# A change to a kernel

A Trainium2 kernel in raw Bass. Each change is traced through the code before it is run; then its result is given, and at the end why.

## The inputs

The reference program's inputs, by name, type and shape:

~~~text
x: float32 [8, 256, 256]
cond_2048: float32 [8, 512]
mask_BxSx1_fk1: float32 [8, 256, 1]
L0_cond_ln_g: float32 [256]
L0_cond_ln_b: float32 [256]
L0_cond_ada_w: float32 [768, 512]
L0_cond_ada_b: float32 [768]
L0_cond_in_proj_w: float32 [1024, 256]
L0_cond_conv_w: float32 [512, 4]
L0_cond_conv_b: float32 [512]
L0_cond_x_proj_w: float32 [96, 512]
L0_cond_dt_proj_w: float32 [512, 64]
L0_cond_dt_proj_b: float32 [512]
L0_cond_A_log: float32 [512, 16]
L0_cond_D_param: float32 [512]
L0_cond_out_proj_w: float32 [256, 512]
L1_cond_ln_w: float32 [256]
L1_cond_ln_b: float32 [256]
L1_cond_Wq: float32 [256, 256]
L1_cond_bq: float32 [256]
L1_cond_Wk: float32 [256, 256]
L1_cond_bk: float32 [256]
L1_cond_Wv: float32 [256, 256]
L1_cond_bv: float32 [256]
L1_cond_W_emb: float32 [512, 512]
L1_cond_b_emb: float32 [512]
L1_cond_ln2_w: float32 [256]
L1_cond_ln2_b: float32 [256]
L1_cond_W_out: float32 [256, 256]
L1_cond_b_out: float32 [256]
~~~

## The kernel

This version passes the check below. Parts that the changes do not touch are left out, as marked.

~~~python
from contextlib import ExitStack
import concourse.bass as bass
from concourse import mybir
F32 = mybir.dt.float32
BF16 = mybir.dt.bfloat16
ALU = mybir.AluOpType
ACT = mybir.ActivationFunctionType
AX = mybir.AxisListType
P = 128
NB, T, D, DI, N = 8, 256, 256, 512, 16
RANK, TAPS, HEADS = 64, 4, 8
DH = D // HEADS
KC = 512 // P
KD = D // P
DC = DI // P
TC = T // P
NQ = 4
UPC = N // NQ
U = DC * UPC
NU = NQ * T
EPS = 1e-5
BIG = 1e37
MASKED = 1e6
DBUF, XBUF = 10, 3
BEHIND = 5
THIRDS = (0, 64, 96)
SPLIT = THIRDS[-1] + 1
ONES_ROW = RANK + 2 * N
LAST_B = NB - 1
NROW = (4 * D + NB * T) // P
COLS = {}
_at = 0
for _name, _n in (("A_log", DC * N), ("conv_w", DC * TAPS), ("conv_b", DC), ("D_par", DC), ("ln_g", KD),
                  ("ln_b", KD), ("ada_b", 2 * KD), ("emb_b", 2 * KD), ("ln1_w", KD), ("ln1_b", KD), ("ln2_w", KD),
                  ("ln2_b", KD), ("mask", NB * TC),
                  ("bias_rows", 4 * D // P), ("mask_rows", NB * T // P)):
    COLS[_name] = (_at, _at + _n)
    _at += _n
NPAR = _at
FIRST, LAST = -26, NB * U + 26
def due(g, slot):
    b, at = divmod(g - slot, U)
    return b if at == 0 and 0 <= b < NB else None
def by_pool(g):
    return g % U in (1, 5, 9, 13) and g > 1
def pool_units(g):
    return sum(by_pool(i) for i in range(g))
def dve_units(g):
    return g - pool_units(g)
def summed_after(g):
    return g - 1 if g >= 1 and by_pool(g - 1) else None
def sums_until(g):
    return g + 2 if by_pool(g) else g if g >= 1 and by_pool(g - 1) else g + 1
def due_by(g, slot, by):
    if g == U + slot + by:
        return 1
    b = due(g, slot)
    return None if b == 1 else b
def due_soon(g, slot):
    if g == U + slot - 4:
        return 1
    b = due(g, slot)
    return None if b == 1 else b
def build(nc, a, out):
    ctx = ExitStack()
    with ctx:
        def sb(name, shape):
            return ctx.enter_context(nc.sbuf_tensor(name, shape, F32))
        def sbb(name, shape):
            return ctx.enter_context(nc.sbuf_tensor(name, shape, BF16))
        def ps(name, shape):
            return ctx.enter_context(nc.psum_tensor(name, shape, F32))
        def sem(name):
            return ctx.enter_context(nc.semaphore(name))
        par = sb("par", [P, NPAR])
        ident = sb("ident", [P, P])
        blockmask = sb("blockmask", [P, P])
        cT = sb("cT", [P, KC, NB])
        win = sb("win", [P, KD, 2 * DI])
        wxp = sb("wxp", [P, DC, RANK + 2 * N])
        wdt = sb("wdt", [ONES_ROW + 1, DI])
        wo = sb("wo", [P, DC, D])
        wqkvo = sb("wqkvo", [P, 4, KD, D])
        ones3 = sbb("ones3", [SPLIT, T])
        rows3 = sbb("rows3", [SPLIT, 4 * D + NB * T])
        parts = sbb("parts", [P, 3, NROW])
        rest = sb("rest", [P, NROW])
        gb8 = sb("gb8", [NB, D])
        gate8 = sb("gate8", [NB, D])
        gate = sb("gate", [P, 2, D])
        mods = sb("mods", [P, 4 * KD, NB])
        m0s, m0b = sb("m0s", [P, KD, NB]), sb("m0b", [P, KD, NB])
        m1s, m1b = sb("m1s", [P, KD, NB]), sb("m1b", [P, KD, NB])
        Aneg = sb("Aneg", [P, DC * N])
        mhalf = sb("mhalf", [P, TC])
        xg = sb("xg", [P, XBUF, TC, D])
        st0, mv0 = sb("st0", [P, TC, 6]), sb("mv0", [P, TC, 2])
        ve0, rs0, nb0 = sb("ve0", [P, TC]), sb("rs0", [P, TC]), sb("nb0", [P, TC])
        xhat = sb("xhat", [P, TC, D])
        xnT = sb("xnT", [P, KD, T])
        u = sb("u", [P, 2, DC, T])
        zs = sb("zs", [P, 2, TC, DI])
        xdbl = sb("xdbl", [ONES_ROW + 1, T])
        conv = sb("conv", [P, DC, T])
        vln = conv
        dt, dtu = sb("dt", [P, 2, DC, T]), sb("dtu", [P, 2, DC, T])
        Br, Cr = sb("Br", [P, N, T]), sb("Cr", [P, N, T])
        hs = sb("hs", [P, DBUF, NQ, T])
        yg = sb("yg", [P, DC, T])
        ygT = sb("ygT", [P, TC, DI])
        uD = sb("uD", [P, 2, T])
        x1 = sb("x1", [P, 2, TC, D])
        st1, mv1 = sb("st1", [P, TC, 6]), sb("mv1", [P, TC, 2])
        ve1, rs1, nb1 = sb("ve1", [P, TC]), sb("rs1", [P, TC]), sb("nb1", [P, TC])
        xh = sb("xh", [P, TC, D])
        xT = sb("xT", [P, KD, T])
        qmax, rq = sb("qmax", [P, TC, HEADS]), sb("rq", [P, TC, HEADS])
        qe = sb("qe", [P, TC, D])
        kmax, ksum, rk = sb("kmax", [P, KD]), sb("ksum", [P, KD]), sb("rk", [P, KD])
        ke = sb("ke", [P, KD, T])
        vm = sb("vm", [P, TC, D])
        qT, kT = sb("qT", [P, KD, T]), sb("kT", [P, TC, D])
        att = sb("att", [P, KD, P])
        yq = qe
        st2, mv2 = sb("st2", [P, TC, 6]), sb("mv2", [P, TC, 2])
        ve2, rs2, nb2 = sb("ve2", [P, TC]), sb("rs2", [P, TC]), sb("nb2", [P, TC])
        fin = sb("fin", [P, TC, D])
        gate_dram = nc.dram_tensor("gate_rows", (NB, D), F32, kind="Internal").ap()
        rows_dram = nc.dram_tensor("rows_split", (3, 4 * D + NB * T), BF16, kind="Internal").ap()
        bc_dram = nc.dram_tensor("bc_rows", (2, 2 * N, T), F32, kind="Internal").ap()
        ring = ps("ring", [P, 2, NQ, T])
        sums = ps("sums", [P, 2 * TC, P])
        YT, spare = sums[:, 0:TC, :], sums[:, TC:2 * TC, :]
        PX = ps("PX", [P, 2, T])
        PY = ps("PY", [P, 2, T])
        PZ = ps("PZ", [P, 2, T])
        staged = hs[:, 5:10].rearrange("p s n t -> p (s n t)")
        adaT = staged[:, 0:3 * KC * D].rearrange("p (k s e) -> p k s e", k=KC, s=3)
        embT = staged[:, 3 * KC * D:5 * KC * D].rearrange("p (k s e) -> p k s e", k=KC, s=2)
        s_ld_par = sem("ld_par")
        s_ld_ident = sem("ld_ident")
        s_ld_ada = sem("ld_ada")
        s_ld_emb = sem("ld_emb")
        s_ld_win2 = sem("ld_win2")
        s_ld_win = sem("ld_win")
        s_ld_w = sem("ld_w")
        s_ld_post = sem("ld_post")
        s_pool_const = sem("pool_const")
        s_sc_ready = sem("sc_ready")
        s_aexp_ready = sem("aexp_ready")
        s_aneg_ready = sem("aneg_ready")
        s_mod_mm = sem("mod_mm")
        s_mod_ready = sem("mod_ready")
        s_emb_mm = sem("emb_mm")
        s_emb_ready = sem("emb_ready")
        s_m0_ready = sem("m0_ready")
        s_gate8_ready = sem("gate8_ready")
        s_gate_stored = sem("gate_stored")
        s_split_step = sem("split_step")
        s_split_ready = sem("split_ready")
        s_split_stored = sem("split_stored")
        s_rows_ready = sem("rows_ready")
        s_st0_ready = sem("st0_ready")
        s_ve0_ready = sem("ve0_ready")
        s_rs0_ready = sem("rs0_ready")
        s_xhat_ready = sem("xhat_ready")
        s_xT_mm = sem("xT_mm")
        s_xn_ready = sem("xn_ready")
        s_xz_mm = sem("xz_mm")
        s_conv0_ready = sem("conv0_ready")
        s_tap_done = sem("tap_done")
        s_u_ready = sem("u_ready")
        s_z_ready = sem("z_ready")
        s_xp_mm = sem("xp_mm")
        s_xdbl_ready = sem("xdbl_ready")
        s_bc_stored = sem("bc_stored")
        s_dt_mm = sem("dt_mm")
        s_vpos_ready = sem("vpos_ready")
        s_vabs_ready = sem("vabs_ready")
        s_vexp_ready = sem("vexp_ready")
        s_vln_ready = sem("vln_ready")
        s_dt_sum = sem("dt_sum")
        s_dtu_ready = sem("dtu_ready")
        s_dt_ready = sem("dt_ready")
        s_da_ready = sem("da_ready")
        s_dbu_first = sem("dbu_first")
        s_dbu_ready = sem("dbu_ready")
        s_scan_done = sem("scan_done")
# ... lines 189 to 235 left out
        x_loaded = [sem(f"x_loaded{i}") for i in range(XBUF)]
        b_loaded, c_loaded = [sem(f"b_loaded{q}") for q in range(UPC)], [sem(f"c_loaded{q}") for q in range(UPC)]
        gate_loaded = [sem(f"gate_loaded{i}") for i in range(2)]
        s_out_stored = sem("out_stored")
# ... lines 240 to 248 left out
        s_last_stored = sem("last_stored")
        def pcol(name, lo=0, hi=None):
            s, e = COLS[name]
            return par[:, s + lo:(e if hi is None else s + hi)]
        def xz_bank(b, h):
            if b == 0:
                return (PX, PY, PZ, ring[:, 0, 0:2, :])[h]
            return (PX, PY, PX, PY)[h] if b == 1 else PX
        def y_bank(b):
            return ring[:, 0, 0:2, :] if b == LAST_B else PY
        def z_bank(b):
            return ring[:, 0, 2:4, :] if b == LAST_B else PZ
        def v_bank(b):
            return ring[:, 1, 0:2, :] if b == LAST_B else PY
        def k_bank(b):
            return ring[:, 1, 2:4, :] if b == LAST_B else PZ
        def last_half(c):
            return (y_bank(LAST_B), PX)[c][:, 0, :]
        def xT_of(b):
            return xnT if b == LAST_B else xT
        def xh_of(b):
            return xhat if b == LAST_B else xh
        def flat(bank):
            return bank.rearrange("p e t -> p (e t)")
        def over_batches(col):
            return col.unsqueeze(2).to_broadcast([P, col.shape[1], NB])
        block = ctx.enter_context(nc.Block())
        @block.sync
        def _(sp):
            def load_x(b):
                if b >= XBUF:
                    sp.wait_ge(s_x1_ready, b - XBUF + 1)
                sp.dma_start(xg[:, b % XBUF], a["x"][b].rearrange("(c p) d -> p c d", p=P)).then_inc(
                    x_loaded[b % XBUF], 16)
            def broadcast_b(b, q):
                if b >= 1:
                    sp.wait_ge(s_dbu_ready, U * b - UPC + q)
                sp.dma_start(Br[:, NQ * q:NQ * q + NQ],
                             bc_dram[b % 2, NQ * q:NQ * q + NQ].unsqueeze(0).to_broadcast([P, NQ, T])).then_inc(b_loaded[q], 16)
            def broadcast_c(b, q):
                if b >= 1:
                    last = U * b - UPC + q
                    if by_pool(last):
                        sp.wait_ge(s_hc_pool, pool_units(last + 1))
                    else:
                        sp.wait_ge(s_hc_dve, dve_units(last + 1))
                sp.dma_start(Cr[:, NQ * q:NQ * q + NQ],
                             bc_dram[b % 2, N + NQ * q:N + NQ * q + NQ].unsqueeze(0).to_broadcast([P, NQ, T])).then_inc(
                                 c_loaded[q], 16)
            def broadcast_bc(b):
# ... lines 299 to 301 left out
                if b == 0:
                    broadcast_b(b, 0)
                    for q in range(1, UPC):
                        broadcast_b(b, q)
                        broadcast_c(b, q - 1)
                    broadcast_c(b, UPC - 1)
                else:
                    for q in range(UPC):
                        broadcast_b(b, q)
                    for q in range(UPC):
                        broadcast_c(b, q)
            def load_gate(b):
                if b >= 2:
                    sp.wait_ge(s_gated, b - 1)
                sp.dma_start(gate[:, b % 2, :], gate_dram[b].unsqueeze(0).to_broadcast([P, D])).then_inc(
                    gate_loaded[b % 2], 16)
            def store(b):
                sp.wait_ge(s_fin_ready, b + 1)
                sp.dma_start(out[b].rearrange("(c p) d -> p c d", p=P), fin[:, :, :]).then_inc(s_out_stored, 16)
            def load_seg(tile, src, seg, n, sem):
                sp.dma_start(tile, src[:, seg:seg + n].rearrange("(k p) e -> p k e", p=P)).then_inc(sem, 16)
# ... lines 323 to 372 left out
        def _(pool):
# ... lines 374 to 386 left out
            def rstd(ready, b, mv, ve, rs, nb, ve_sem, rs_sem, nbp_sem):
                pool.wait_ge(ready, 2 * TC * (b + 1))
                nc.gpsimd.tensor_scalar(ve[:, :], mv[:, :, 1], EPS, None, ALU.add).then_inc(ve_sem, 1)
                pool.wait_ge(ve_sem, b + 1)
                nc.gpsimd.tensor_tensor(rs[:, :], ve[:, :], mhalf[:, :], ALU.pow).then_inc(rs_sem, 1)
                pool.wait_ge(rs_sem, 2 * b + 1)
                nc.gpsimd.tensor_tensor(nb[:, :], mv[:, :, 0], rs[:, :], ALU.mult).then_inc(nbp_sem, 1)
                pool.wait_ge(nbp_sem, b + 1)
                nc.gpsimd.tensor_scalar(nb[:, :], nb[:, :], -1.0, None, ALU.mult).then_inc(rs_sem, 1)
            def rstd0(b):
                if b >= 1:
                    pool.wait_ge(s_xhat_ready, TC * b)
                rstd(s_st0_ready, b, mv0, ve0, rs0, nb0, s_ve0_ready, s_rs0_ready, s_nbp0)
            def softplus_sum(b, h):
                pool.wait_ge(s_vln_ready, 2 * b + h + 1)
                half = slice(2 * h, 2 * h + 2)
                nc.gpsimd.tensor_tensor(dt[:, b % 2, half], dt[:, b % 2, half], vln[:, half], ALU.add).then_inc(
                    s_dt_sum, 1)
                pool.wait_ge(s_dt_sum, 2 * b + h + 1)
                nc.gpsimd.tensor_tensor(dtu[:, b % 2, half], dt[:, b % 2, half], u[:, b % 2, half],
                                        ALU.mult).then_inc(s_dtu_ready, 1)
                pool.wait_ge(s_dtu_ready, 2 * b + h + 1)
                nc.gpsimd.memset(dt[:, b % 2, half, 0:1], BIG).then_inc(s_dt_ready, 1)
            def softplus_0(b):
                if b >= 1:
                    softplus_sum(b, 0)
            def softplus_1(b):
                softplus_sum(b, 1)
            def inputs_of(b, i):
                g, dc, q = U * b + i, i // UPC, i % UPC
                if g == 0:
                    return
# ... lines 419 to 430 left out
            def states_times_c(b, i):
                g, q = U * b + i, i % UPC
                pool.wait_ge(s_scan_done, g + 1)
                if i < 2 * UPC:
                    pool.wait_ge(c_loaded[q], 16 * (b + 1))
                nc.gpsimd.tensor_tensor(hs[:, g % DBUF], hs[:, g % DBUF], Cr[:, NQ * q:NQ * q + NQ, :],
                                        ALU.mult).then_inc(s_hc_pool, 1)
            def residual(b):
                pool.wait_ge(s_gated, b + 1)
                nc.gpsimd.tensor_tensor(x1[:, b % 2], x1[:, b % 2], xg[:, b % XBUF], ALU.add).then_inc(s_x1_ready, 1)
            def rstd1(b):
                if b >= 1:
                    pool.wait_ge(s_xh_ready, TC * b)
                rstd(s_st1_ready, b, mv1, ve1, rs1, nb1, s_ve1_ready, s_rs1_ready, s_nbp1)
            def rstd2(b):
                if b >= 1:
                    pool.wait_ge(s_yh_ready, TC * b)
                rstd(s_st2_ready, b, mv2, ve2, rs2, nb2, s_ve2_ready, s_rs2_ready, s_nbp2)
            for g in range(FIRST, LAST):
                if 0 <= g < NB * U:
                    inputs_of(g // U, g % U)
                if 0 <= g - BEHIND < NB * U and by_pool(g - BEHIND):
                    states_times_c((g - BEHIND) // U, (g - BEHIND) % U)
                for slot, step in ((-17, rstd0), (-1, softplus_0), (3, softplus_1), (26, residual), (28, rstd1),
                                   (40, rstd2)):
                    b = due(g, slot)
                    if b is not None and not (b == LAST_B and slot > 20) and not (b == LAST_B - 1 and step is rstd2):
                        step(b)
            def last_rstd(c, mv, ve, rs, nb, st_sem, rs_sem):
                pool.wait_ge(st_sem, 4 * c + 4)
                nc.gpsimd.tensor_tensor(rs[:, c:c + 1], ve[:, c:c + 1], mhalf[:, c:c + 1], ALU.pow).then_inc(rs_sem, 1)
                pool.wait_ge(rs_sem, 2 * c + 1)
                nc.gpsimd.tensor_tensor(nb[:, c:c + 1], mv[:, c, 0:1], rs[:, c:c + 1], ALU.mult).then_inc(rs_sem, 1)
# ... lines 464 to 471 left out
        def _(act):
            def setup():
                act.wait_ge(s_ld_par, 32)
                nc.scalar.activation(cT[:, :, :], cT[:, :, :], ACT.Silu).then_inc(s_sc_ready, 1)
                nc.scalar.activation(Aneg[:, :], pcol("A_log"), ACT.Exp).then_inc(s_aexp_ready, 1)
            def normalize(dst, src, rs, nb, ready, cs=range(TC)):
                for c in cs:
                    nc.scalar.activation(dst[:, c, :], src[:, c, :], ACT.Identity, bias=nb[:, c:c + 1],
                                         scale=rs[:, c:c + 1]).then_inc(ready, 1)
            def normalize0(b):
                act.wait_ge(s_rs0_ready, 2 * b + 2)
                if b >= 1:
                    act.wait_ge(s_xT_mm, b)
                normalize(xhat, xg[:, b % XBUF], rs0, nb0, s_xhat_ready)
            def modulated(b):
                act.wait_ge(s_xT_mm, b + 1)
                if b == 0:
                    act.wait_ge(s_m0_ready, 2 * KD)
                for k in range(KD):
                    nc.scalar.activation(xnT[:, k, :], PX[:, k, :], ACT.Identity, bias=m0b[:, k, b:b + 1],
                                         scale=m0s[:, k, b:b + 1]).then_inc(s_xn_ready, 1)
            def conv_last_tap(b, h):
                act.wait_ge(s_xz_mm, 4 * b + h + 1)
                if b >= 1:
                    act.wait_ge(s_dt_sum, 2 * b - 1 + h)
                for e in range(2):
                    dc = 2 * h + e
                    nc.scalar.activation(conv[:, dc, :], xz_bank(b, h)[:, e, :], ACT.Identity, bias=pcol("conv_b", dc, dc + 1),
                                         scale=pcol("conv_w", TAPS * dc + 3, TAPS * dc + 4)).then_inc(s_conv0_ready, 1)
            def copy_z(b):
                if b == 0:
                    return
                act.wait_ge(s_xz_mm, 4 * b + 3)
                if b >= 2:
                    act.wait_ge(s_ygT_ready, DC * (b - 1))
                nc.scalar.activation(zs[:, b % 2, 0, :], flat(xz_bank(b, 2)), ACT.Copy).then_inc(s_z_ready, 1)
            def silu_z_first(b):
                if b == 0:
                    act.wait_ge(s_xz_mm, 3)
                    nc.scalar.activation(zs[:, 0, 0, :], flat(PZ), ACT.Silu).then_inc(s_z_ready, 2)
                else:
                    act.wait_ge(s_z_ready, 3 * b + 1)
                    nc.scalar.activation(zs[:, b % 2, 0, :], zs[:, b % 2, 0, :], ACT.Silu).then_inc(s_z_ready, 1)
            def silu_z_second(b):
                act.wait_ge(s_xz_mm, 4 * b + 4)
                nc.scalar.activation(zs[:, b % 2, 1, :], flat(xz_bank(b, 3)), ACT.Silu).then_inc(s_z_ready, 1)
            def silu_u(b):
                act.wait_ge(s_tap_done, 3 * DC * (b + 1))
                if b >= 2:
                    act.wait_ge(s_uD_ready, DC * (b - 1))
                nc.scalar.activation(u[:, b % 2], conv[:, :, :], ACT.Silu).then_inc(s_u_ready, 1)
            def copy_xdbl(b):
                act.wait_ge(s_xp_mm, b + 1)
                if b >= 1:
                    act.wait_ge(s_bc_stored, 16 * b)
                nc.scalar.activation(xdbl[0:ONES_ROW, :], PX[0:ONES_ROW, 0, :], ACT.Copy).then_inc(s_xdbl_ready, 1)
            def softplus_parts(b, h):
                half = slice(2 * h, 2 * h + 2)
                act.wait_ge(s_dt_mm, 2 * b + h + 1)
                if b >= 2:
                    act.wait_ge(s_da_ready, U * (b - 1))
                    act.wait_ge(s_dtu_ready, 2 * (b - 1))
                nc.scalar.activation(dt[:, b % 2, half], PX[:, :, :], ACT.Relu).then_inc(s_vpos_ready, 1)
                act.wait_ge(s_u_ready, b + 1)
                nc.scalar.activation(vln[:, half], PX[:, :, :], ACT.Abs).then_inc(s_vabs_ready, 1)
                if (b, h) != (0, 1):
                    softplus_log(b, h)
            def softplus_log(b, h):
                half = slice(2 * h, 2 * h + 2)
                act.wait_ge(s_vabs_ready, 2 * b + h + 1)
                nc.scalar.activation(vln[:, half], vln[:, half], ACT.Exp, scale=-1.0).then_inc(s_vexp_ready, 1)
                act.wait_ge(s_vexp_ready, 2 * b + h + 1)
                nc.scalar.activation(vln[:, half], vln[:, half], ACT.Ln, bias=1.0).then_inc(s_vln_ready, 1)
            def skip_term(b, dc):
                if DC * b + dc >= 2:
                    act.wait_ge(s_uD_added, DC * b + dc - 1)
                nc.scalar.activation(uD[:, dc % 2, :], u[:, b % 2, dc, :], ACT.Copy,
                                     scale=pcol("D_par", dc, dc + 1)).then_inc(s_uD_ready, 1)
            def decays(b, i):
                g, dc, q = U * b + i, i // UPC, i % UPC
                if i % (U // 2) == 0:
                    act.wait_ge(s_dt_ready, 2 * b + i // (U // 2) + 1)
                if g == 0:
                    act.wait_ge(s_aneg_ready, 1)
                if g >= 2:
                    if by_pool(g - 2):
                        act.wait_ge(s_scan_done, g - 1)
                    else:
                        act.wait_ge(s_hc_dve, dve_units(g - 1))
                for j in range(NQ):
# ... lines 562 to 565 left out
            def copy_yg(b):
                for h, bank in ((0, z_bank(b)), (1, y_bank(b))):
                    act.wait_ge(s_yback_mm, 2 * b + h + 1)
                    if b >= 1:
                        act.wait_ge(s_out_mm, b)
                    nc.scalar.activation(yg[:, 2 * h:2 * h + 2, :], bank[:, :, :], ACT.Copy).then_inc(s_yg_ready, 1)
            def normalize1(b):
                act.wait_ge(s_rs1_ready, 2 * b + 2)
                if b >= 1:
                    act.wait_ge(s_yT_mm, b)
                normalize(xh, x1[:, b % 2], rs1, nb1, s_xh_ready)
            def normalize2(b):
                act.wait_ge(s_rs2_ready, 2 * b + 2)
                act.wait_ge(s_x1T_mm, b + 1)
                normalize(xh, yq, rs2, nb2, s_yh_ready)
            def norm1(b):
                act.wait_ge(s_x1T_mm, b + 1)
                if 1 <= b < LAST_B:
                    act.wait_ge(s_o_mm, b)
                for k in range(KD):
                    nc.scalar.activation(xT_of(b)[:, k, :], z_bank(b)[:, k, :], ACT.Identity, bias=pcol("ln1_b", k, k + 1),
                                         scale=pcol("ln1_w", k, k + 1)).then_inc(s_xT_ready, 1)
            def exp_q(b):
                act.wait_ge(s_qsub_ready, b + 1)
                nc.scalar.activation(qe[:, :, :], qe[:, :, :], ACT.Exp).then_inc(s_qe_ready, 1)
            def exp_k(b):
                act.wait_ge(s_kmax_ready, b + 1)
                for k in range(KD):
                    nc.scalar.activation(ke[:, k, :], k_bank(b)[:, k, :], ACT.Exp, bias=kmax[:, k:k + 1],
                                         accum_out=ksum[:, k:k + 1]).then_inc(s_ke_ready, 1)
            def mask_v(b):
                act.wait_ge(s_v_mm, b + 1)
                for c in range(TC):
                    nc.scalar.activation(vm[:, c, :], v_bank(b)[:, c, :], ACT.Copy,
                                         scale=pcol("mask", TC * b + c, TC * b + c + 1)).then_inc(s_v_ready, 1)
            def copy_qT(b):
                act.wait_ge(s_qT_mm, b + 1)
                nc.scalar.activation(qT[:, :, :], z_bank(b)[:, :, :], ACT.Copy).then_inc(s_qT_ready, 1)
            def copy_kT(b):
                act.wait_ge(s_kT_mm, b + 1)
                nc.scalar.activation(kT[:, :, :], PY[:, :, :], ACT.Copy).then_inc(s_kT_ready, 1)
            def silu_h(b):
                act.wait_ge(s_yT_mm, b + 1)
                act.wait_ge(s_emb_ready, 1 + 3 * KD)
                for k in range(KD):
                    nc.scalar.activation(xT_of(b)[:, k, :], z_bank(b)[:, k, :], ACT.Silu, bias=m1b[:, k, b:b + 1],
                                         scale=m1s[:, k, b:b + 1]).then_inc(s_hT_ready, 1)
            def last_normalize1(c):
                act.wait_ge(s_last_rs1, 2 * c + 2)
                normalize(xhat, x1[:, LAST_B % 2], rs1, nb1, s_xh_ready, (c,))
            def last_normalize2(c):
                act.wait_ge(s_last_rs2, 2 * c + 2)
                act.wait_ge(s_x1T_mm, NB)
                normalize(xhat, yq, rs2, nb2, s_yh_ready, (c,))
            def last_yg(dcs, bank):
                n = len(dcs)
                act.wait_ge(s_last_yback, dcs[-1] + 1)
                act.wait_ge(s_out_mm, LAST_B)
                nc.scalar.activation(yg[:, dcs[0]:dcs[0] + n, :], bank[:, 0:n, :], ACT.Copy).then_inc(s_last_yg, n)
            def last_copy_kT():
                act.wait_ge(s_kT_mm, NB)
                nc.scalar.activation(kT[:, :, :], PX[:, :, :], ACT.Copy).then_inc(s_kT_ready, 1)
# ... lines 628 to 645 left out
            def conv_last_tap_0(b):
                conv_last_tap(b, 0)
            def conv_last_tap_1(b):
                conv_last_tap(b, 1)
            def softplus_parts_0(b):
                softplus_parts(b, 0)
            def softplus_parts_1(b):
                softplus_parts(b, 1)
# ... lines 654 to 666 left out
            for g in range(FIRST, NB * U):
                if 0 <= g < NB * U:
                    decays(g // U, g % U)
                for dc in range(DC):
                    b = due(g, UPC * dc - 2)
                    if b is not None:
                        skip_term(b, dc)
                if g == LAST_B * U + 14:
                    last_yg((2,), PX)
                for slot, step in ((-17, normalize0), (-16, modulated), (-15, conv_last_tap_0), (-14, conv_last_tap_1),
                                   (-11, copy_z), (-6, copy_xdbl), (-5, softplus_parts_0), (-3, softplus_parts_1),
                                   (19, copy_yg), (25, normalize1), (26, norm1), (30, exp_q), (30, exp_k), (31, mask_v), (32, copy_qT),
                                   (33, copy_kT), (38, normalize2)):
                    late = 1 if step in (conv_last_tap_0, conv_last_tap_1) else 0
                    b = due_soon(g, slot) if step is normalize0 else due_by(g, slot, late)
                    if b is not None:
                        step(b)
                if g == 1:
                    softplus_log(0, 1)
                if g == LAST_B * U + 13:
                    last_yg((0, 1), PX)
                if (g + 9) % U == 0 and 0 <= (g + 9) // U < NB + 3:
                    silus((g + 9) // U)
            last_steps()
        @block.vector
        def _(dve):
            V = nc.vector
            def stats(b, src, st, mv, ready):
                for c in range(TC):
                    V.bn_stats(st[:, c, :], src[:, c, :]).then_inc(ready, 1)
                for c in range(TC):
                    dve.wait_ge(ready, 2 * TC * b + TC)
                    V.bn_aggr(mv[:, c, :], st[:, c, :]).then_inc(ready, 1)
            def stats0(b):
                dve.wait_ge(x_loaded[b % XBUF], 16 * (b // XBUF + 1))
                if b >= 1:
                    dve.wait_ge(s_ve0_ready, b)
                stats(b, xg[:, b % XBUF], st0, mv0, s_st0_ready)
            def conv_taps(b, h):
                dve.wait_ge(s_conv0_ready, DC * b + 2 * h + 2)
                for s in range(1, TAPS):
                    for e in range(2):
                        dc = 2 * h + e
                        if s > 1:
                            dve.wait_ge(s_tap_done, 3 * DC * b + 6 * h + 2 * (s - 2) + e + 1)
                        w = pcol("conv_w", TAPS * dc + 3 - s, TAPS * dc + 4 - s)
                        V.scalar_tensor_tensor(conv[:, dc, s:], xz_bank(b, h)[:, e, 0:T - s], w, conv[:, dc, s:], ALU.mult,
                                               ALU.add).then_inc(s_tap_done, 1)
            def first_inputs():
                dve.wait_ge(s_vln_ready, 1)
                V.tensor_tensor(dt[:, 0, 0:2], dt[:, 0, 0:2], vln[:, 0:2], ALU.add).then_inc(s_dt_sum, 1)
                dve.wait_ge(s_dt_sum, 1)
                V.tensor_tensor(dtu[:, 0, 0:2], dt[:, 0, 0:2], u[:, 0, 0:2], ALU.mult).then_inc(s_dtu_ready, 1)
                dve.wait_ge(s_dtu_ready, 1)
                V.memset(dt[:, 0, 0:2, 0:1], BIG).then_inc(s_dt_ready, 1)
                dve.wait_ge(b_loaded[0], 16)
                V.tensor_tensor(hs[:, 0], dtu[:, 0, 0, :].unsqueeze(1).to_broadcast([P, NQ, T]), Br[:, 0:NQ, :],
                                ALU.mult).then_inc(s_dbu_first, 1)
            def scan_unit(b, i):
                g = U * b + i
                q = i % UPC
                dve.wait_ge(s_da_ready, g + 1)
                if g == 0:
                    dve.wait_ge(s_dbu_first, 1)
                else:
                    dve.wait_ge(s_dbu_ready, g)
                driven = hs[:, g % DBUF].rearrange("p n t -> p (n t)")
                decays = ring[:, g % 2].rearrange("p n t -> p (n t)")
                V.tensor_tensor_scan(driven if by_pool(g) else decays, decays, driven, 0.0, ALU.mult, ALU.add).then_inc(
                    s_scan_done, 1)
                if by_pool(g):
                    return
                dve.wait_ge(s_scan_done, g + 1)
                if i < 2 * UPC:
                    dve.wait_ge(c_loaded[q], 16 * (b + 1))
                V.tensor_tensor(hs[:, g % DBUF], ring[:, g % 2], Cr[:, NQ * q:NQ * q + NQ, :], ALU.mult).then_inc(s_hc_dve, 1)
            def gate_y(b, dc):
                dve.wait_ge(s_y_acc, U * b + UPC * (dc + 1))
                dve.wait_ge(s_z_ready, 3 * b + 3)
                if b >= 1:
                    dve.wait_ge(s_yback_mm, 2 * b)
                V.tensor_tensor(ygT[:, :, P * dc:P * dc + P], YT[:, :, :], zs[:, b % 2, :, P * dc:P * dc + P],
                                ALU.mult).then_inc(s_ygT_ready, 1)
            def gate_x(b):
                dve.wait_ge(s_out_mm, b + 1)
                dve.wait_ge(gate_loaded[b % 2], 16 * (b // 2 + 1))
                if b >= 2:
                    dve.wait_ge(s_fin_ready, b - 1)
                V.tensor_tensor(x1[:, b % 2], PY[:, :, :], gate[:, b % 2, :].unsqueeze(1).to_broadcast([P, TC, D]),
                                ALU.mult).then_inc(s_gated, 1)
            def stats1(b):
                dve.wait_ge(s_x1_ready, b + 1)
                stats(b, x1[:, b % 2], st1, mv1, s_st1_ready)
# ... lines 760 to 778 left out
            def sum_k(b):
                dve.wait_ge(s_ke_ready, KD * (b + 1))
                V.reciprocal(rk[:, :], ksum[:, :]).then_inc(s_krec_ready, 1)
            def head_blocks(b):
                dve.wait_ge(s_att_mm, b + 1)
                dve.wait_ge(s_krec_ready, b + 1)
                for k in range(KD):
                    V.scalar_tensor_tensor(att[:, k, :], k_bank(b)[:, 0, P * k:P * k + P], rk[:, k:k + 1], blockmask[:, :],
                                           ALU.mult, ALU.mult).then_inc(s_att_ready, 1)
                if b == LAST_B:
                    dve.wait_ge(s_last_heads, 1)
                sums_q = v_bank(b)[:, 0, 0:TC * HEADS] if b == LAST_B else PZ[:, 1, 0:TC * HEADS]
                V.reciprocal(rq[:, :, :].rearrange("p c h -> p (c h)"), sums_q).then_inc(s_qrec_ready, 1)
            def normalize_q(b):
                dve.wait_ge(s_y_mm, b + 1)
                dve.wait_ge(s_qrec_ready, b + 1)
                dve.wait_ge(s_qT_mm, b + 1)
                V.tensor_tensor(yq[:, :, :].rearrange("p c (h e) -> p (c h) e", h=HEADS),
                                PY[:, :, :].rearrange("p c (h e) -> p (c h) e", h=HEADS),
                                rq[:, :, :].rearrange("p c h -> p (c h)").unsqueeze(2).to_broadcast(
                                    [P, TC * HEADS, DH]), ALU.mult).then_inc(s_yq_ready, 1)
            def stats2(b):
                dve.wait_ge(s_yq_ready, b + 1)
                stats(b, yq, st2, mv2, s_st2_ready)
            def finish(b):
                dve.wait_ge(s_o_mm, b + 1)
                if b >= 1:
                    dve.wait_ge(s_out_stored, 16 * b)
                V.tensor_tensor(fin[:, :, :], PY[:, :, :], x1[:, b % 2], ALU.add).then_inc(s_fin_ready, 1)
# ... lines 808 to 836 left out
            def setup_gate8():
                dve.wait_ge(s_emb_mm, 2)
                V.tensor_tensor(gate8[:, :], PZ[0:NB, 1, :], gb8[:, :], ALU.add).then_inc(s_gate8_ready, 1)
# ... lines 840 to 852 left out
            def last_moments(c, st, mv, ve, src, st_sem):
                V.bn_stats(st[:, c, :], src[:, c, :]).then_inc(st_sem, 1)
                dve.wait_ge(st_sem, 4 * c + 1)
                V.bn_aggr(mv[:, c, :], st[:, c, :]).then_inc(st_sem, 1)
                dve.wait_ge(st_sem, 4 * c + 2)
                V.tensor_scalar(ve[:, c:c + 1], mv[:, c, 1:2], EPS, None, ALU.add).then_inc(st_sem, 1)
                V.tensor_scalar(mv[:, c, 0:1], mv[:, c, 0:1], -1.0, None, ALU.mult).then_inc(st_sem, 1)
            def last_x1(c):
                b, i = LAST_B, LAST_B % 2
# ... lines 862 to 883 left out
            def last_finish(c):
                i = LAST_B % 2
                dve.wait_ge(s_o_mm, LAST_B + c + 1)
                V.tensor_tensor(x1[:, i, c], last_half(c), x1[:, i, c], ALU.add).then_inc(s_last_out, 1)
# ... lines 888 to 902 left out
            def conv_taps_0(b):
                conv_taps(b, 0)
            def conv_taps_1(b):
                conv_taps(b, 1)
            for g in range(FIRST, NB * U):
# ... lines 908 to 911 left out
                for dc in range(DC):
                    b = due(g, UPC * (dc + 1))
                    if b is not None:
                        gate_y(b, dc)
                for slot, step in ((-25, stats0), (-16, conv_taps_0), (-14, conv_taps_1), (21, gate_x),
                                   (22, stats1), (27, max_qk), (30, sum_k), (32, head_blocks), (33, normalize_q),
                                   (34, stats2), (40, finish)):
                    b = due_by(g, slot, 2 if step in (conv_taps_0, conv_taps_1) else 0)
                    if b is not None:
                        step(b)
                if g == -21:
# ... lines 923 to 928 left out
        def _(pe):
            M = nc.tensor.matmul
            def keep_on(n, first=False):
                for i in range(n):
                    M(spare, ones3[:, 0:P], ones3[:, :], start=first and i == 0, stop=False, skip_group_check=True)
            def transposes(dst, src):
                for k in range(2):
                    for c in range(2):
                        ins = nc.tensor.transpose(dst[:, k, P * c:P * c + P], src[:, c, P * k:P * k + P], ident[:, :])
                return ins
            def setup_mods(pm, w, lo):
                for j in range(2 * KD):
                    for k in range(KC):
                        ins = M(pm[:, j, :], w[:, k, lo + j // KD, P * (j % KD):P * (j % KD) + P], cT[:, k, :],
                                start=(k == 0), stop=(k == KC - 1))
                return ins
            def setup_ada():
                pe.wait_ge(s_pool_const, 4)
                keep_on(40, True)
                pe.wait_ge(s_sc_ready, 1)
                pe.wait_ge(s_ld_ada, 32)
                pm = PX[:, 0, 0:2 * KD * NB].rearrange("p (j b) -> p j b", b=NB)
                setup_mods(pm, adaT, 0).then_inc(s_mod_mm, 1)
                keep_on(4)
            def setup_emb():
                pe.wait_ge(s_ld_emb, 64)
                pe.wait_ge(s_z_ready, 3)
                pe.wait_ge(s_tap_done, 3 * DC)
                for k in range(KC):
                    ins = M(PZ[0:NB, 1, :], cT[:, k, :], adaT[:, k, 2], start=(k == 0), stop=(k == KC - 1))
                ins.then_inc(s_emb_mm, 1)
                pm = PZ[:, 0, 0:2 * KD * NB].rearrange("p (j b) -> p j b", b=NB)
                setup_mods(pm, embT, 0).then_inc(s_emb_mm, 1)
            def transpose_x(b):
                pe.wait_ge(s_xhat_ready, TC * (b + 1))
                if b == 0:
                    pe.wait_ge(s_ld_ident, 16)
                    pe.wait_ge(s_mod_ready, 1)
                if b >= 1:
                    pe.wait_ge(s_vabs_ready, 2 * b)
                transposes(PX, xhat).then_inc(s_xT_mm, 1)
                if b == 0:
                    keep_on(8)
            def in_proj(b, h):
# ... lines 973 to 984 left out
                elif h <= 2:
                    pe.wait_ge(s_tap_done, 3 * DC * b + 6 * h)
                else:
                    pe.wait_ge(s_z_ready, 3 * b + 1)
                if h < 2:
                    for e in range(2):
                        lo = P * (2 * h + e)
                        for k in range(KD):
                            ins = M(xz_bank(b, h)[:, e, :], win[:, k, lo:lo + P], xnT[:, k, :], start=(k == 0),
                                    stop=(k == KD - 1))
                else:
                    c = h - 2
                    for k in range(KD):
                        ins = M(flat(xz_bank(b, h)), xnT[:, k, P * c:P * c + P], win[:, k, DI:2 * DI], start=(k == 0),
                                stop=(k == KD - 1))
                ins.then_inc(s_xz_mm, 1)
                if b == 0 and h == 3:
                    keep_on(12)
            def x_proj(b):
# ... lines 1004 to 1013 left out
            def dt_proj(b, h):
                if h == 0:
                    pe.wait_ge(s_xdbl_ready, b + 1)
                else:
                    pe.wait_ge(s_vabs_ready, 2 * b + 1)
                for e in range(2):
                    lo = P * (2 * h + e)
                    ins = M(PX[:, e, :], wdt[:, lo:lo + P], xdbl[:, :], start=True, stop=True)
                ins.then_inc(s_dt_mm, 1)
                if b == 0:
                    keep_on(8)
            def sum_states(b, i):
                g, dc, q = U * b + i, i // UPC, i % UPC
                if by_pool(g):
                    pe.wait_ge(s_hc_pool, pool_units(g + 1))
                else:
                    pe.wait_ge(s_hc_dve, dve_units(g + 1))
                if q == 0:
                    pe.wait_ge(s_uD_ready, DC * b + dc + 1)
                    if DC * b + dc >= 1:
                        pe.wait_ge(s_ygT_ready, DC * b + dc)
                    for c in range(TC):
                        ins = M(YT[:, c, :], uD[:, dc % 2, P * c:P * c + P], ident[:, :], is_transpose=True,
                                start=(c == 0), stop=False, skip_group_check=True)
                    ins.then_inc(s_uD_added, 1)
                for j in range(NQ):
                    for c in range(TC):
                        ins = M(YT[:, c, :], hs[:, g % DBUF, j, P * c:P * c + P], ident[:, :], is_transpose=True,
                                start=False, stop=(q == UPC - 1 and j == NQ - 1 and c == TC - 1),
                                skip_group_check=True)
                ins.then_inc(s_y_acc, 1)
# ... lines 1045 to 1058 left out
            def out_proj(b):
                if b == 0:
                    pe.wait_ge(s_ld_post, 16 * 6)
                    pe.wait_ge(s_rows_ready, 48)
                pe.wait_ge(s_yg_ready, 2 * (b + 1))
                for c in range(TC):
                    ins = out_half(PY[:, c, :], c)
                ins.then_inc(s_out_mm, 1)
            def last_back(dcs, bank, until):
                pe.wait_ge(s_ygT_ready, DC * LAST_B + until)
                for i, dc in enumerate(dcs):
                    for c in range(TC):
                        ins = nc.tensor.transpose(bank[:, i, P * c:P * c + P], ygT[:, c, P * dc:P * dc + P], ident[:, :])
                ins.then_inc(s_last_yback, len(dcs))
            def out_part(c, dcs):
                for k in dcs:
                    ins = M(last_half(c), yg[:, k, P * c:P * c + P], wo[:, k, :], start=(k == 0), stop=(k == DC - 1),
                            skip_group_check=True)
                return ins
            def last_early():
                pe.wait_ge(s_last_yg, 3)
                for c in range(TC):
                    out_part(c, (0, 1, 2))
            def out_half(dst, c):
                for k in range(DC):
                    ins = M(dst, yg[:, k, P * c:P * c + P], wo[:, k, :], start=(k == 0), stop=(k == DC - 1))
                return ins
            def transpose_x1(b):
                pe.wait_ge(s_xh_ready, TC * (b + 1))
                pe.wait_ge(s_yg_ready, 2 * b + 1)
                if b >= 1:
                    pe.wait_ge(s_hT_ready, KD * b)
                transposes(PZ, xh).then_inc(s_x1T_mm, 1)
            def bias_rows(dst, w):
                M(dst[:, :, :], ones3[:, 0:P], rows3[:, D * w:D * w + D].unsqueeze(1).to_broadcast([SPLIT, TC, D]), start=True,
                  stop=False, skip_group_check=True)
            def half_rows(dst, w, b, c):
                for k in range(KD):
                    ins = M(dst, xT_of(b)[:, k, P * c:P * c + P], wqkvo[:, w, k, :], start=False,
                            stop=(k == KD - 1), skip_group_check=True)
                return ins
            def rows(dst, w, b):
                bias_rows(dst, w)
                for c in range(TC):
                    ins = half_rows(dst[:, c, :], w, b, c)
                return ins
            def q_and_k(b):
                pe.wait_ge(s_xT_ready, KD * (b + 1))
                pe.wait_ge(s_gated, b + 1)
                if b >= 1:
                    pe.wait_ge(s_fin_ready, b)
                rows(PY, 0, b).then_inc(s_q_mm, 1)
                for h in range(KD):
                    M(PZ[:, h, :], rows3[:, D + P * h:D + P * h + P], ones3[:, :], start=True, stop=False)
                    for k in range(KD):
                        M(PZ[:, h, :], wqkvo[:, 1, k, P * h:P * h + P], xT[:, k, :], start=False, stop=False)
                    ins = M(PZ[:, h, :], ones3[:, 0:P], rows3[:, 4 * D + T * b:4 * D + T * b + T], start=False, stop=True)
                ins.then_inc(s_k_mm, 1)
            def v_rows(b):
                pe.wait_ge(s_qsub_ready, b + 1)
                rows(PY, 2, b).then_inc(s_v_mm, 1)
            def transpose_qk(b):
                pe.wait_ge(s_qe_ready, b + 1)
                pe.wait_ge(s_ke_ready, KD * (b + 1))
                transposes(PZ, qe).then_inc(s_qT_mm, 1)
                pe.wait_ge(s_v_ready, TC * (b + 1))
                transposes(PY, ke).then_inc(s_kT_mm, 1)
            def head_sums(b):
                for c in range(TC):
                    for h in range(KD):
                        lo = HEADS * c + HEADS // KD * h
                        ins = M(v_bank(b)[:, 0, lo:lo + HEADS // KD] if b == LAST_B else PZ[:, 1, lo:lo + HEADS // KD], qT[:, h, P * c:P * c + P], blockmask[:, 0::DH], start=True,
                                stop=True)
                return ins
            def k_times_v(b):
                pe.wait_ge(s_kT_ready, b + 1)
                if b < LAST_B:
                    pe.wait_ge(s_qT_ready, b + 1)
                    head_sums(b)
                for h in range(KD):
                    for c in range(TC):
                        ins = M(k_bank(b)[:, 0, P * h:P * h + P], kT[:, c, P * h:P * h + P], vm[:, c, P * h:P * h + P],
                                start=(c == 0), stop=(c == TC - 1))
                ins.then_inc(s_att_mm, 1)
            def q_times_att(b):
                pe.wait_ge(s_att_ready, KD * (b + 1))
                for c in range(TC):
                    for h in range(KD):
                        ins = M(PY[:, c, P * h:P * h + P], qT[:, h, P * c:P * c + P], att[:, h, :], start=True,
                                stop=True)
                ins.then_inc(s_y_mm, 1)
            def transpose_y(b):
                pe.wait_ge(s_yh_ready, TC * (b + 1))
                if b + 1 < LAST_B:
                    pe.wait_ge(s_yg_ready, 2 * b + 3)
                transposes(PZ, xh).then_inc(s_yT_mm, 1)
            def output(b):
                pe.wait_ge(s_hT_ready, KD * (b + 1))
                if b + 1 < LAST_B:
                    pe.wait_ge(s_gated, b + 2)
                rows(PY, 3, b).then_inc(s_o_mm, 1)
            def turn_half(dst, src, c):
                for k in range(KD):
                    ins = nc.tensor.transpose(dst[:, k, P * c:P * c + P], src[:, c, P * k:P * k + P], ident[:, :])
                return ins
            def last_steps():
                b = LAST_B
                y, z, v, k = y_bank(b), z_bank(b), v_bank(b), k_bank(b)
                last_back((3,), z, DC)
                pe.wait_ge(s_last_yg, DC)
                for c in range(TC):
                    out_part(c, (3,)).then_inc(s_out_mm, 1)
                k_times_v(b - 1)
                for h in range(KD):
                    M(k[:, h, :], rows3[:, D + P * h:D + P * h + P], ones3[:, :], start=True, stop=False, skip_group_check=True)
                    M(k[:, h, :], ones3[:, 0:P], rows3[:, 4 * D + T * b:4 * D + T * b + T], start=False, stop=False,
                      skip_group_check=True)
                bias_rows(v, 2)
                q_times_att(b - 1)
                keep_on(10)
                pe.wait_ge(s_xh_ready, TC * b + 1)
                turn_half(z, xhat, 0)
                keep_on(3)
                pe.wait_ge(s_xh_ready, TC * b + 2)
                turn_half(z, xhat, 1).then_inc(s_x1T_mm, 1)
                pe.wait_ge(s_gated, NB)
                bias_rows(y, 0)
                keep_on(4)
                for j in range(KD):
                    pe.wait_ge(s_xT_ready, KD * LAST_B + j + 1)
                    for h in range(KD):
                        ins = M(k[:, h, :], wqkvo[:, 1, j, P * h:P * h + P], xnT[:, j, :], start=False, stop=(j == KD - 1),
                                skip_group_check=True)
                ins.then_inc(s_k_mm, 1)
                for c in range(TC):
                    ins = half_rows(y[:, c, :], 0, b, c)
                ins.then_inc(s_q_mm, 1)
                pe.wait_ge(s_ke_ready, KD * NB)
                transposes(PX, ke).then_inc(s_kT_mm, 1)
                for c in range(TC):
                    ins = half_rows(v[:, c, :], 2, b, c)
                ins.then_inc(s_v_mm, 1)
                pe.wait_ge(s_qe_ready, NB)
                transposes(z, qe).then_inc(s_qT_mm, 1)
                pe.wait_ge(s_v_ready, TC * NB)
                k_times_v(b)
                pe.wait_ge(s_qT_ready, NB)
                head_sums(b).then_inc(s_last_heads, 1)
                pe.wait_ge(s_yh_ready, TC * b)
                transposes(PZ, xh).then_inc(s_yT_mm, 1)
                pe.wait_ge(s_att_ready, KD * NB)
                for c in range(TC):
                    for h in range(KD):
                        ins = M(last_half(c)[:, P * h:P * h + P], qT[:, h, P * c:P * c + P], att[:, h, :], start=True, stop=True)
                    ins.then_inc(s_y_mm, 1)
                output(b - 1)
                keep_on(4)
                pe.wait_ge(s_yh_ready, TC * b + 1)
                turn_half(z, xhat, 0)
                pe.wait_ge(s_yh_ready, TC * b + 2)
                turn_half(z, xhat, 1).then_inc(s_yT_mm, 1)
                for c in range(TC):
                    M(last_half(c), ones3[:, 0:P], rows3[:, 3 * D:4 * D], start=True, stop=False, skip_group_check=True)
                keep_on(6)
                for j in range(KD):
                    pe.wait_ge(s_hT_ready, KD * LAST_B + j + 1)
                    for c in range(TC):
                        ins = M(last_half(c), xnT[:, j, P * c:P * c + P], wqkvo[:, 3, j, :], start=False, stop=(j == KD - 1),
                                skip_group_check=True)
                        if j == KD - 1:
                            ins.then_inc(s_o_mm, 1)
            def in_proj_0(b):
                in_proj(b, 0)
            def in_proj_1(b):
                in_proj(b, 1)
            def in_proj_2(b):
                in_proj(b, 2)
            def in_proj_3(b):
                in_proj(b, 3)
            def dt_proj_0(b):
                dt_proj(b, 0)
            def dt_proj_1(b):
                dt_proj(b, 1)
            setup_ada()
            for g in range(FIRST, NB * U):
                if 0 <= g < NB * U and not by_pool(g):
                    sum_states(g // U, g % U)
                    if summed_after(g) is not None:
                        sum_states(summed_after(g) // U, summed_after(g) % U)
                if g == LAST_B * U + 12:
                    pe.wait_ge(s_last_yg, 2)
                    last_back((2,), PX, 3)
                for slot, step in ((17, transpose_back), (19, out_proj), (-19, transpose_x), (-18, in_proj_0), (-16, in_proj_1), (-14, in_proj_2),
                                   (-13, in_proj_3), (39, output), (-9, x_proj), (-8, dt_proj_0), (-6, dt_proj_1),
                                   (23, transpose_x1), (24, q_and_k),
                                   (28, v_rows), (29, transpose_qk), (31, k_times_v), (31, q_times_att),
                                   (35, transpose_y)):
                    b = due_by(g, slot, -2 if step is in_proj_1 else 1 if step is in_proj_2 else 2 if step is in_proj_3 else 0)
                    if b is not None and not (b == LAST_B - 1 and step in (k_times_v, q_times_att)):
                        step(b)
                if g == LAST_B * U + 10:
                    pe.wait_ge(s_vabs_ready, 2 * NB)
                    last_back((0, 1), PX, 2)
                if g == LAST_B * U + 14:
                    last_early()
                if g == -2:
                    setup_emb()
            last_steps()
def kernel(x, cond_2048, mask_BxSx1_fk1, L0_cond_ln_g, L0_cond_ln_b, L0_cond_ada_w, L0_cond_ada_b, L0_cond_in_proj_w,
           L0_cond_conv_w, L0_cond_conv_b, L0_cond_x_proj_w, L0_cond_dt_proj_w, L0_cond_dt_proj_b, L0_cond_A_log,
           L0_cond_D_param, L0_cond_out_proj_w, L1_cond_ln_w, L1_cond_ln_b, L1_cond_Wq, L1_cond_bq, L1_cond_Wk,
           L1_cond_bk, L1_cond_Wv, L1_cond_bv, L1_cond_W_emb, L1_cond_b_emb, L1_cond_ln2_w, L1_cond_ln2_b,
           L1_cond_W_out, L1_cond_b_out):
    import numpy as np
    import concourse.bacc as bacc
    from concourse.bass_utils import run_bass_kernel_spmd
    def cols(v):
        v = np.asarray(v)
        v = v.reshape(v.shape[0] // P, P, -1)
        return v.transpose(1, 0, 2).reshape(P, -1)
    par = np.concatenate([
        cols(L0_cond_A_log), cols(L0_cond_conv_w), cols(L0_cond_conv_b), cols(L0_cond_D_param),
        cols(L0_cond_ln_g), cols(L0_cond_ln_b), cols(np.asarray(L0_cond_ada_b)[:2 * D]), cols(L1_cond_b_emb),
        cols(L1_cond_ln_w), cols(L1_cond_ln_b), cols(L1_cond_ln2_w), cols(L1_cond_ln2_b),
        cols(np.asarray(mask_BxSx1_fk1).reshape(-1)),
        np.concatenate([np.asarray(v).reshape(-1) for v in (L1_cond_bq, L1_cond_bk, L1_cond_bv, L1_cond_b_out)]).reshape(P, -1),
        np.asarray(mask_BxSx1_fk1).reshape(P, -1)], axis=1)
    heads = np.arange(P) // DH
    arrays = {
        "x": x, "cT": np.asarray(cond_2048).T, "par": par, "ident": np.eye(P, dtype=np.float32),
        "blockmask": (heads[:, None] == heads[None, :]).astype(np.float32), "ada_wT": np.asarray(L0_cond_ada_w).T,
        "ada_b": L0_cond_ada_b, "in_wT": np.asarray(L0_cond_in_proj_w).T, "xp_wT": np.asarray(L0_cond_x_proj_w).T,
        "dt_wT": np.asarray(L0_cond_dt_proj_w).T, "dt_b": L0_cond_dt_proj_b, "out_wT": np.asarray(L0_cond_out_proj_w).T, "Wq": L1_cond_Wq,
        "Wk": L1_cond_Wk, "Wv": L1_cond_Wv, "W_out": L1_cond_W_out, "W_emb": L1_cond_W_emb,
    }
    arrays = {k: np.ascontiguousarray(v) for k, v in arrays.items()}
    nc = bacc.Bacc("TRN2", target_bir_lowering=False, num_devices=1)
    aps = {k: nc.dram_tensor(f"in_{k}", v.shape, mybir.dt.from_np(v.dtype), kind="ExternalInput").ap()
           for k, v in arrays.items()}
    out = nc.dram_tensor("out", (NB, T, D), F32, kind="ExternalOutput").ap()
    build(nc, aps, out)
    r = run_bass_kernel_spmd(nc, [{f"in_{k}": v for k, v in arrays.items()}], core_ids=[0])
    return r.results[0]["out"]
~~~

## The check

Each version is built for the chip and then run in the instruction-level simulator with its race detector on. The run must end, and the outputs must be finite and agree with the reference within bounds. A version can fail by a data race, a semaphore race, a deadlock, NaN or inf, wrong values, a read of memory that it has not written, or a refusal by the build. The simulator fills memory that was never written with NaN and refuses most reads of bytes that still belong to an earlier tile.

## Change 1, to the kernel above

~~~diff
--- before.py
+++ after.py
@@ -42,15 +42,17 @@
     b, at = divmod(g - slot, U)
     return b if at == 0 and 0 <= b < NB else None
 def by_pool(g):
-    return g % U in (1, 5, 9, 13) and g > 1
+    return g % U in (1, 5, 9, 11, 13) and g > 1
 def pool_units(g):
     return sum(by_pool(i) for i in range(g))
 def dve_units(g):
     return g - pool_units(g)
+def deferred(g):
+    return by_pool(g) and g % UPC != UPC - 1
 def summed_after(g):
-    return g - 1 if g >= 1 and by_pool(g - 1) else None
+    return g - 1 if g >= 1 and deferred(g - 1) else None
 def sums_until(g):
-    return g + 2 if by_pool(g) else g if g >= 1 and by_pool(g - 1) else g + 1
+    return g + 2 if deferred(g) else g if g >= 1 and deferred(g - 1) else g + 1
 def due_by(g, slot, by):
     if g == U + slot + by:
         return 1
@@ -1241,7 +1243,7 @@
                 dt_proj(b, 1)
             setup_ada()
             for g in range(FIRST, NB * U):
-                if 0 <= g < NB * U and not by_pool(g):
+                if 0 <= g < NB * U and not deferred(g):
                     sum_states(g // U, g % U)
                     if summed_after(g) is not None:
                         sum_states(summed_after(g) // U, summed_after(g) % U)
~~~

### Trace

1. The diff, hunk by hunk.
 - `by_pool`: adds position 11 of each batch of 16 units (dc 2, q 3). It touches `hs`, `ring`, `Cr` group 3, `s_hc_pool`, `s_hc_dve`, and all counts from `pool_units` and `dve_units`.
 - `deferred`: new, a Pool unit whose q is not 3.
 - `summed_after`, `sums_until`: use `deferred`, so they touch `s_y_acc` counts.
 - PE loop: skips only deferred units.

2. Order of the PE sums. PE at g=8 sums 8; g=9 is skipped; g=10 sums 10 then 9; g=11 sums 11; g=12 sums 12, and `deferred(11)` is false, so nothing follows; g=13 is skipped; g=14 sums 14 then 13; g=15 sums 15. Each unit appears once. For dc 2 the order is 8, 10, 9, 11. `start=(c == 0)` stays on unit 8's skip term, and the stop at `q == UPC - 1` stays last.

3. Does `sums_until` match? Unit 9 gives 11: eleven sums have ended after 0..8, 10, 9. Unit 10 gives 10, 11 gives 12, 12 gives 13, 13 gives 15 and 14 gives 14. All match the order above.

4. Counts for unit 11. `states_times_c` raises `s_hc_pool` for 5, 9, 11 in batch 0; PE waits `pool_units(12)` = 3. `dve_units(13)` = 10, and DVE has multiplied 0-4, 6-8, 10, 12: ten. In batch 7, unit 123 is the 38th Pool product (4+6·5=34, then 113, 117, 121, 123), and `pool_units(124)` = 38.

5. Ring reuse. Scan 11 reads decays in `ring[:, 1]` and writes `hs[:, 1]`. ACT at 13 takes `by_pool(g - 2)` and waits `s_scan_done` 12, the increment of that scan. No DVE product reads that ring slot afterwards. Unit 12 waits `dve_units(11)`, which includes unit 10.

6. Does Pool read `Cr` group 3 before it lands? `i < 2 * UPC` is false for 11, and Pool never waits `c_loaded[3]`. However, it waits `s_scan_done` 12; DVE issued scan 11 only after units 3 and 7, which are not Pool units, waited `c_loaded[3]` for 16(b+1). The load is ordered through DVE.

7. Can the next batch overwrite `Cr` group 3 under Pool's read? `broadcast_c(1, 3)` waits for DVE unit 15 only, which says nothing of unit 11. The same SP stream has already passed `broadcast_c(1, 1)`, where `last` is 13 and the wait is `pool_units(14)` = 4, covering 5, 9, 11, 13. The loop issues q in ascending order, so that wait closes the hazard.

8. Is there a cycle? PE at 11 now waits for Pool iteration 16, after `inputs_of(16)`. DVE at 12 in `gate_y` waits `s_y_acc` 12, so it too depends on that iteration. Pool must get there without PE past 10 or DVE past unit 12's product. `softplus_0(1)` at Pool 15 needs `s_vln_ready` 3 from ACT 11, which needs PE's `dt_proj_0` at 8. `copy_xdbl(1)` at ACT 10 needs `x_proj` at PE 7. The B broadcasts precede the C broadcasts; q=0 needs `s_dbu_ready` 12. PE 10 in `dt_proj_1` waits `s_vabs_ready` 3, also ACT 11. No printed edge returns to PE 11.

9. A middle batch: PE 27 waits Pool 32. On the way Pool meets `rstd1(0)` at 28 (stats from DVE 22), `softplus_0(2)` and `rstd0(3)` at 31 (ACT 27, DVE 23). ACT 25 waits Pool 28, PE 23 waits ACT 25, and none needs PE 27. ACT 27 waits scan 25. Stores wait for `finish` at position 8, and x loads for `residual` at Pool position 10; both come earlier. Slot reuse in `inputs_of` is in left-out lines, as is most of SP's schedule, so their exact waits are not judged.

10. Last batch. Pool reaches unit 123 at iteration 128, with no inputs left; `rstd1(6)` at 124 needs DVE 118. PE 123 then sums, DVE 124 runs `gate_y` dc 2 on `s_y_acc` 124, and PE 124 gets `s_ygT_ready` 31. PE's wait for `s_last_yg` 2 is met by ACT 125, whose decays wait scan 123. Deferring 123 would have closed a cycle here; `g % UPC != UPC - 1` prevents it.

11. Legality. The new Pool product has `hs` and `Cr`, both SBUF. The scan form with SBUF output is already used for unit 9. PE waits on the product's own increment before it reads `hs`.

12. Weighing. The riskiest access is Pool's read of `Cr` group 3 against the next broadcast; `sp.wait_ge(s_hc_pool, pool_units(last + 1))` at q=1 closes it. The remaining doubt is a cycle through unseen SP or setup lines. The forecast is a pass.

Verdict before the run: it passes the check (chance of passing: 86 in 100).

### Result

The version passed the check. It also gave the right result on a Trainium2 chip.

## Why change 1 passed

A near version deadlocked:

~~~text
DeadlockException: Deadlock detected!
simulate(): machine quiescent with 53 timeline(s) still parked — deadlock:
  core 0 I-1119: parked on SemWait { wait: SyncWait { sync_type: semaphore, id: 149, ant_name: Some("hc_dve"), wait_mode: sem_ge_imm, wait_value: Some(9), wait_reg: None }, receive_overhead_ns: 8 }
  core 0 I-111: parked on SemWait { wait: SyncWait { sync_type: semaphore, id: 149, ant_name: Some("hc_dve"), wait_mode: sem_ge_imm, wait_value: Some(11), wait_reg: None }, receive_overhead_ns: 0 }
[cut]
~~~

From that version to this one:

~~~diff
--- before.py
+++ after.py
@@ -43,13 +43,15 @@
     return b if at == 0 and 0 <= b < NB else None
 def by_pool(g):
-    return g % U in (1, 4, 7, 10, 13) and g > 4
+    return g % U in (1, 5, 9, 11, 13) and g > 1
 def pool_units(g):
     return sum(by_pool(i) for i in range(g))
 def dve_units(g):
     return g - pool_units(g)
+def deferred(g):
+    return by_pool(g) and g % UPC != UPC - 1
 def summed_after(g):
-    return g - 1 if g >= 1 and by_pool(g - 1) else None
+    return g - 1 if g >= 1 and deferred(g - 1) else None
 def sums_until(g):
-    return g + 2 if by_pool(g) else g if g >= 1 and by_pool(g - 1) else g + 1
+    return g + 2 if deferred(g) else g if g >= 1 and deferred(g - 1) else g + 1
 def due_by(g, slot, by):
     if g == U + slot + by:
@@ -1242,5 +1244,5 @@
             setup_ada()
             for g in range(FIRST, NB * U):
-                if 0 <= g < NB * U and not by_pool(g):
+                if 0 <= g < NB * U and not deferred(g):
                     sum_states(g // U, g % U)
                     if summed_after(g) is not None:
~~~

The easiest place to break is a Pool unit with q = 3, the last of its dc group. Unit 11 is one. Were it deferred, PE at g=12 would run `sum_states(12)` first. With q = 0, that waits for `s_ygT_ready` 3. `gate_y(0, 2)` raises it only after `s_y_acc` 12, which needs unit 11's sum, queued behind unit 12's. `g % UPC != UPC - 1` in `deferred` prevents this: PE sums 11 at its own turn.

The near version deferred every Pool unit, and 7 is its first, also q = 3. PE at g=8 sums 8 before 7 and waits for `s_ygT_ready` 2. `gate_y(0, 1)` waits for `s_y_acc` 8, while only the seven sums 0 to 6 can have ended.

The message shows waiters downstream and does not name this pair. `hc_dve` 9 is `dve_units(10)`, likely ACT's `decays` at g=11, wanting DVE's product 9. `hc_dve` 11 is `dve_units(13)`, likely `broadcast_c(1, 0)`. Both fit a DVE halted in `gate_y` at g=8.

The rule comes from the code: no sum of a group may sit behind the next group's first sum on the PE queue. Before the change the Pool units had q = 1, so `by_pool` itself kept them clear.

The trace in hindsight. The forecast was right. Step 10 decided it: deferring 123 closes a cycle, and `g % UPC != UPC - 1` prevents it. The cycle exists at every such unit, from unit 11 on, not just in the last batch. Step 2's order, 8, 10, 9, 11, already shows the same fact. Step 12 gave first rank to the `Cr` overwrite, which is ordered, while the near version's run points at the deferral. One clause of step 7 is false: the wait for DVE unit 15 does cover unit 11. DVE runs `gate_y(0, 2)` at g=12, before unit 15, and it waits for `s_y_acc` 12; the twelfth sum is unit 11's, and PE starts it only after `s_hc_pool` 3. The wait at q=1 that step 7 names orders the overwrite as well, so its conclusion holds.

Steps 8 and 9 rested partly on unseen waits in `inputs_of`, `x_proj`, `silus` and SP's schedule. The pass settles their doubt about a cycle in the simulator, and the stated chip result agrees.

To carry over. When a change moves work onto units whose PE sums are deferred past a neighbour, check the last unit of each accumulation group: the neighbour may be the next group's first, waiting for a reader that needs the deferred sum.
